# A change to a kernel

A Trainium2 kernel in raw Bass. Each change is traced through the code before it is run; then its result is given, and at the end why.

## The inputs

From the reference program:

~~~python
kernel_name = 'mk_prb_d1_jaxref_r8_b21353'
_drawn_inputs = setup_inputs
def setup_inputs(seed: int=0):
    np.random.seed(seed)
    _w = jnp.asarray
    def _L0_attn_setup():
        import jax, jax.numpy as jnp
        import numpy as np
        import math
        N_EMBED = 256
        N_HEAD = 16
        HEAD_DIM = N_EMBED // N_HEAD // 2
        LAYER = 2
        LAMBDA_INIT = 0.8 - 0.6 * math.exp(-0.3 * (LAYER - 1))
        B, T = (2, 256)
        EPS = 1e-05
        def _causal_sdpa(q, k, v):
            Tq = q.shape[2]
            scale = 1.0 / math.sqrt(q.shape[-1])
            scores = jnp.einsum('bhqd,bhkd->bhqk', q, k) * scale
            mask = jnp.tril(jnp.ones((Tq, Tq), dtype=bool))
            scores = jnp.where(mask, scores, -jnp.inf)
            probs = jax.nn.softmax(scores, axis=-1)
            return jnp.einsum('bhqk,bhkv->bhqv', probs, v)
        key = jax.random.key(seed)
        ks = jax.random.split(key, 7)
        s = 1.0 / math.sqrt(N_EMBED)
        return {'x': jax.random.normal(ks[0], (B, T, N_EMBED), dtype=jnp.float32), 'Wqkv': jax.random.normal(ks[1], (N_EMBED, 3 * N_EMBED), dtype=jnp.float32) * s, 'Wproj': jax.random.normal(ks[2], (N_EMBED, N_EMBED), dtype=jnp.float32) * s, 'lambda_q1': jax.random.normal(ks[3], (HEAD_DIM,), dtype=jnp.float32) * 0.1, 'lambda_k1': jax.random.normal(ks[4], (HEAD_DIM,), dtype=jnp.float32) * 0.1, 'lambda_q2': jax.random.normal(ks[5], (HEAD_DIM,), dtype=jnp.float32) * 0.1, 'lambda_k2': jax.random.normal(ks[6], (HEAD_DIM,), dtype=jnp.float32) * 0.1}
    _L0_attn_in = _L0_attn_setup()
    def _L0_ffn_setup():
        import jax, jax.numpy as jnp
        import numpy as np
        BF16 = jnp.bfloat16
        E4M3 = jnp.float8_e4m3fn
        FEATURES = 256
        HIDDEN = 1024
        B, S = (4, 256)
        def _qdot(x, w, out_dtype=BF16):
            return jnp.dot(x.astype(E4M3), w.astype(E4M3), preferred_element_type=out_dtype)
        key = jax.random.key(seed)
        k1, k2, k3 = jax.random.split(key, 3)
        x = jax.random.normal(k1, (B, S, FEATURES), dtype=BF16)
        w_gating = jax.random.normal(k2, (2, FEATURES, HIDDEN), dtype=jnp.float32) / np.sqrt(FEATURES)
        w_linear = jax.random.normal(k3, (HIDDEN, FEATURES), dtype=jnp.float32) / np.sqrt(HIDDEN)
        return {'x': x, 'w_gating': w_gating, 'w_linear': w_linear}
    _L0_ffn_in = _L0_ffn_setup()
    _d = {'L0_attn_x': _L0_attn_in['x'], 'L0_attn_Wqkv': _L0_attn_in['Wqkv'], 'L0_attn_Wproj': _L0_attn_in['Wproj'], 'L0_attn_lambda_q1': _L0_attn_in['lambda_q1'], 'L0_attn_lambda_k1': _L0_attn_in['lambda_k1'], 'L0_attn_lambda_q2': _L0_attn_in['lambda_q2'], 'L0_attn_lambda_k2': _L0_attn_in['lambda_k2'], 'L0_ffn_w_gating': _L0_ffn_in['w_gating'], 'L0_ffn_w_linear': _L0_ffn_in['w_linear']}
    _x0 = _d['L0_attn_x']
    _d['L0_attn_x'] = jax.random.normal(jax.random.fold_in(jax.random.key(seed), 1), (1, 1024, 256), dtype=_x0.dtype)
    del _x0
    return _d
def setup_inputs(seed=0):
    import zlib
    import numpy as np
    out = dict(_drawn_inputs(seed))
    spreads = {}
    factors = {'L0_attn_lambda_k1': 41.885, 'L0_attn_lambda_q2': 6.881, 'L0_attn_lambda_k2': 4.014}
    for name, (base, spread) in spreads.items():
        noise = np.random.default_rng([zlib.crc32(name.encode()), seed]).standard_normal(out[name].shape)
        drawn = base * np.exp(spread * noise) if base else spread * noise
        out[name] = jnp.asarray(drawn.astype(out[name].dtype))
    for name, factor in factors.items():
        out[name] = (out[name] * factor).astype(out[name].dtype)
    return out
~~~

## The kernel

This version passes the check below. Parts that the changes do not touch are left out, as marked.

~~~python
import math
from contextlib import ExitStack
import concourse.bass as bass
from concourse import mybir
ALU = mybir.AluOpType
ACT = mybir.ActivationFunctionType
AX_X = mybir.AxisListType.X
F32 = mybir.dt.float32
BF16 = mybir.dt.bfloat16
FP8 = mybir.dt.float8e4
I32 = mybir.dt.int32
F32R = mybir.dt.float32r
P = 128
T = 1024
C = 256
TB = T // P
KC = C // P
HEADS = 16
DK = 8
DV = 16
HG = 4
J = 4
BR = 2
GROUPS = HG * BR
HID = 1024
HC = HID // P
HALF = 512
NPART = 3
VW = 32
RING = 4
EPS = 1e-5
LAMBDA_INIT = 0.8 - 0.6 * math.exp(-0.3)
SCALE = 1.0 / math.sqrt(DK)
NEG = -3.0e38
ROOT_SCALE = 1.0 / (DV * (1.0 - LAMBDA_INIT) ** 2)
MARGIN = 1.02
SAFE = 40.0
CHUNKS = [
    [(0, 4, 0)], [(3, 1, 384), (1, 3, 128)], [(2, 2, 256), (6, 2, 768)], [(0, 4, 512)], [(4, 4, 512)],
    [(7, 1, 896), (5, 3, 640)], [(1, 4, 512)], [(2, 4, 512)], [(3, 4, 512)],
]
DIAGONALS = {0: [0], 1: [0, 128], 2: [0, 256], 4: [0], 5: [0, 128]}
NC = len(CHUNKS)
ITEMS = NC * J
PER_UNIT = 3
STEPS = ITEMS // PER_UNIT
UNITS = GROUPS * STEPS
BRANCH = HG * STEPS
KEPT = 6
STACKS = 4
MIXED, LAST = 2, 8
QK_UNITS = [(0, 0), (1, 0), (0, 1), (1, 1), (2, 0), (3, 0), (2, 1), (3, 1)]
FFN = [(h, c + s * HC // 2) for s in range(2) for h in range(2) for c in range(HC // 2)]
PAIR = [2, 1, 0, 2, 1, 3, 0, 2, 1, 3, 0, 2, 1, 3, 0, 2]
QK_BANK = (4, 5, 0, 1)
NORM_BANK = (7, 7)
V_BANK = (6, 7, 6, 7)
WARM_UP, KEEP_UP = 10, 3
Y_BANK = (7, 7, 0, 0, 2, 2, 3, 4)
V_AT = {0: (1, 2), 1: (3,), 2: (4,), 3: (5,), 4: (6,), 5: (7,)}
QK_AT = {8: (4, 0, 0, 256), 9: (4, 0, 256, 256), 13: (4, 1, 0, 512), 17: (5, 0, 0, 512), 20: (5, 1, 0, 256),
         21: (5, 1, 256, 256), 25: (6, 0, 0, 512), 29: (6, 1, 0, 512), 32: (7, 0, 0, 256), 33: (7, 0, 256, 256),
         37: (7, 1, 0, 512)}
NORM_AT = 41
DOWN_AT = {44: (0, 0, 4), 45: (0, 4, 8), 49: (1, 0, 8), 53: (2, 0, 8), 56: (3, 0, 4), 57: (3, 4, 8), 64: (4, 0, 8),
           67: (5, 0, 4), 68: (5, 4, 8), 75: (6, 0, 8), 78: (7, 0, 4), 79: (7, 4, 8)}
REST_AT, Y_AT = 83, 87
def last_unit(chunk):
    return (chunk * J + J - 1) // PER_UNIT
def wide_first(c):
    return sorted(range(len(CHUNKS[c])), key=lambda p: -CHUNKS[c][p][1])
def due(g, c):
    late = ((5, 5), (5, 5), (5, 5), (5, 5), (5, 4), (4, 3), (3, 3), (3, 2))[g][c >= 6]
    return g * STEPS + last_unit(c) + late
def diagonals_until(g, c):
    return g * len(DIAGONALS) + sorted(DIAGONALS).index(c) + 1
class Own:
    def __init__(self, eng, sem):
        self.eng, self.sem, self.n = eng, sem, 0
    def mark(self, ins):
        ins.then_inc(self.sem, 1)
        self.n += 1
    def wait(self):
        self.eng.wait_ge(self.sem, self.n)
    def step(self, ins):
        self.mark(ins)
        self.wait()
def diff_attention_ffn_kernel(nc, x, w_qkv, w_proj, lq1, lk1, lq2, lk2, w_gating, w_linear, out):
    x_rows = x[0].rearrange("(b p) c -> p b c", p=P)
    out_rows = out[0].rearrange("(b p) c -> p b c", p=P)
    with ExitStack() as ctx:
        def sb(name, shape, dt):
            return ctx.enter_context(nc.sbuf_tensor(name, shape, dt))
        def sem(name):
            return ctx.enter_context(nc.semaphore(name))
        ps = ctx.enter_context(nc.psum_tensor("ps", [P, 8, HALF], F32))
        probs = sb("probs", [P, KEPT * J, HALF], F32)
        arena = probs[:, :, :].rearrange("p s u -> p (s u)")
        taken = [0]
        def early(words):
            at = taken[0]
            taken[0] += words
            assert taken[0] <= KEPT * J * HALF
            return arena[:, at:at + words]
        w_gate = early(2 * KC * HID).rearrange("p (g k h) -> p g k h", g=2, k=KC)
        w_lin = early(HC * C).rearrange("p (c n) -> p c n", c=HC)
        xn = early(TB * C).rearrange("p (b c) -> p b c", b=TB)
# ... lines 108 to 117 left out
        hidden = area8[:, 0:8 * T].rearrange("p (c t) -> p c t", c=HC)
        x8 = area8[:, 8 * T:10 * T].rearrange("p (k t) -> p k t", k=KC)
        w_gate8 = area8[:, 10 * T:14 * T].rearrange("p (g k h) -> p g k h", g=2, k=KC)
        w_lin8 = area8[:, 14 * T:16 * T].rearrange("p (c n) -> p c n", c=HC)
        w_q = sb("w_q", [P, KC, 3 * C], F32)
        causal = sb("causal", [P, T], BF16)
        o_t = sb("o_t", [P, 2, 16, VW], F32)
        attn1 = sb("attn1", [P, HG, 32, DV], F32)
        squares = sb("squares", [P, 4, T], BF16)
        out_t = squares[:, :, :].rearrange("p i t -> p (i t)").bitcast(F32).rearrange("p (h t) -> p h t", h=2)
        xn_t = sb("xn_t", [P, KC, T], F32)
        fin = xn_t[:, :, :].rearrange("p k t -> p (k t)").rearrange("p (b g d) -> p b g d", b=32, g=HG)
        x_sb = sb("x_sb", [P, TB, C], F32)
        w_p = sb("w_p", [P, 2, C], F32)
        ffn = sb("ffn", [P, TB // 2, HALF], BF16)
        parts = sb("parts", [P, 4, 2, T], F32R)
        parts_f32 = parts[:, :, :, :].bitcast(F32)
        attn2 = parts_f32[:, 0, 0, 0:256].rearrange("p (b d) -> p b d", d=DV)
        square = parts_f32[:, 0, 0, 256:512].rearrange("p (b d) -> p b d", d=DV)
        q_st = sb("q_st", [P, STACKS, T], F32R)
        k_st = sb("k_st", [P, STACKS, T], F32R)
        v_all = sb("v_all", [P, HG, TB, J * VW], F32)
        ident = sb("ident", [P, P], F32)
        picks = sb("picks", [P, BR, 32], BF16)
        stats = sb("stats", [P, TB, 6], F32)
        mean_var = sb("mean_var", [P, TB, 2], F32)
        rstd = sb("rstd", [P, 4, TB], F32)
        lam_in = sb("lam_in", [P, 4, DK], F32)
        lam_w = sb("lam_w", [P, 16], F32)
        lam_junk = sb("lam_junk", [P, 2, DK], F32)
        neg_lam = sb("neg_lam", [P, 1], F32)
        eps = sb("eps", [P, 1], F32)
        root_eps = sb("root_eps", [P, 1], F32)
        norm_most = sb("norm_most", [P, BR, 6], F32)
        bounds = sb("bounds", [P, 2, 32], F32)
        shift = sb("shift", [P, BR, 2, GROUPS], F32)
        flag = sb("flag", [1, 2], I32)
        r_sum = sb("r_sum", [P, 32], F32)
        newton = sb("newton", [P, 4, HG * 32], F32)
        halved = sb("halved", [P, HG * 32], I32)
        max_now = sb("max_now", [P, TB, J], F32)
        max_all = sb("max_all", [P, TB, HG * J], F32)
        max_parts = squares[0:HG * J, 0:NPART, :]
        m_now = sb("m_now", [P, 2, T], BF16)
        ones = sb("ones", [P, P], BF16)
        m_dram = nc.dram_tensor("m_parts", [BR, HG * J, NPART, T], BF16, kind="Internal").ap()
        x_in = [sem(f"x_in{b}") for b in range(TB // 2)]
        wg_in = [sem(f"wg_in{n}") for n in range(4)]
        wq_in, wv_in, wl_in, wp_in, lam_in_s = (sem(n) for n in (
            "wq_in", "wv_in", "wl_in", "wp_in", "lam_in_s"))
        ident_set, causal_set, v_ones, ones_set, picks_set = (sem(n) for n in (
            "ident_set", "causal_set", "v_ones", "ones_set", "picks_set"))
        eps_set = sem("eps_set")
        dve_own, pool_own, dve_general0, dve_went_on = (sem(n) for n in (
            "dve_own", "pool_own", "dve_general0", "dve_went_on"))
        dve_general = [dve_general0, sem("dve_general1")]
        var_ready, root_ready, moved_ready, even_ready, odd_ready, xt_ready, xt_out, x8_ready = (sem(n) for n in (
            "var_ready", "root_ready", "moved_ready", "even_ready", "odd_ready", "xt_ready", "xt_out", "x8_ready"))
        qk_ready, hi_ready, low_ready, v_ready, v_out = (sem(n) for n in (
            "qk_ready", "hi_ready", "low_ready", "v_ready", "v_out"))
        w8_ready, wl8_ready, up_ready, gelu_ready, hidden_ready, down_ready, ffn_out, res_ready = (sem(n) for n in (
            "w8_ready", "wl8_ready", "up_ready", "gelu_ready", "hidden_ready", "down_ready", "ffn_out", "res_ready"))
        dots_ready, lam_exp = sem("dots_ready"), sem("lam_exp")
        squared, norms_ready, norms_taken = (sem(n) for n in ("squared", "norms_ready", "norms_taken"))
        norms_moved, shift_low = sem("norms_moved"), sem("shift_low")
        flag_ready, shift_ready = sem("flag_ready"), sem("shift_ready")
        st_in = [sem(f"stack{g}_in") for g in range(GROUPS)]
        full_ready, one_ready, row_scores, row_taken, max_ready, max_t, max_split, m_written = (
            [sem(f"{n}{br}") for br in range(BR)] for n in (
                "full_ready", "one_ready", "row_scores", "row_taken", "max_ready", "max_t", "max_split", "m_written"))
        m_in = [[sem(f"m_in{br}_{s}") for s in range(2)] for br in range(BR)]
        scores_ready, exp_done, masked = sem("scores_ready"), sem("exp_done"), sem("masked")
        o_ready, o_taken = sem("o_ready"), sem("o_taken")
        ms_ready, rms_ready, out_t_ready, y_ready, y_added, y_copied, y_out = (sem(n) for n in (
            "ms_ready", "rms_ready", "out_t_ready", "y_ready", "y_added", "y_copied", "y_out"))
        block = ctx.enter_context(nc.Block())
        @block.sync
        def _(sp):
            sp.dma_start(x_sb[:, 0, :], x_rows[:, 0, :]).then_inc(x_in[0], 16)
            sp.dma_start(w_q[:, :, 0:C], w_qkv[:, 0:C].rearrange("(k p) c -> p k c", p=P)).then_inc(wq_in, 16)
            sp.dma_start(x_sb[:, 4:6, :], x_rows[:, 4:6, :]).then_inc(x_in[2], 16)
            for n in range(4):
                cols = slice(n // 2 * HALF, (n // 2 + 1) * HALF)
                sp.dma_start(w_gate[:, n % 2, :, cols], w_gating[n % 2, :, cols].rearrange("(k p) h -> p k h", p=P)
                             ).then_inc(wg_in[n], 16)
            sp.dma_start(w_q[:, :, C:3 * C], w_qkv[:, C:3 * C].rearrange("(k p) c -> p k c", p=P)).then_inc(wv_in, 16)
            for n, v in enumerate((lq1, lk1, lq2, lk2)):
                sp.dma_start(lam_in[:, n, :], v.partition_broadcast(P)).then_inc(lam_in_s, 16)
            sp.dma_start(w_lin, w_linear.rearrange("(c p) n -> p c n", p=P)).then_inc(wl_in, 16)
            for j in range(J):
                for e in range(2):
                    sp.dma_start(w_p[32 * j + 16 * e:32 * j + 16 * e + 16, :, :],
                                 w_proj.rearrange("(p e j d) n -> e j d p n", p=2, e=2, j=J)[e, j]
                                 ).then_inc(wp_in, 16)
            def stack(g):
                br, hg = g // HG, g % HG
                for c in range(4):
                    sp.dma_start(q_st[c:P:4, g % STACKS, :].bitcast(F32),
                                 parts_f32[32 * hg:32 * hg + 32, 2 * br, c % 2, :]).then_inc(st_in[g], 16)
                    sp.dma_start(k_st[c:P:4, g % STACKS, :].bitcast(F32),
                                 parts_f32[32 * hg:32 * hg + 32, 2 * br + 1, c // 2, :]).then_inc(st_in[g], 16)
            def maxima(g):
                br, hg = g // HG, g % HG
                for j in range(J):
                    sp.dma_start(m_now[32 * j:32 * j + NPART, g % 2, :], m_dram[br, hg * J + j]
                                 ).then_inc(m_in[br][g % 2], 16)
            def second(i):
                sp.wait_ge(scores_ready, STEPS * (i + 1))
                sp.wait_ge(low_ready, 8)
                stack(HG + i)
            sp.wait_ge(low_ready, 4)
            for g in range(STACKS):
                stack(g)
# ... lines 231 to 265 left out
        def _(pool):
# ... lines 267 to 282 left out
            def square_of(u):
                i, h = QK_UNITS[u]
                cols = slice(h * HALF, (h + 1) * HALF)
                pool.wait_ge(hi_ready, u + 1)
                pool.tensor_tensor(squares[:, i, cols], parts_f32[:, i, 0, cols], parts_f32[:, i, 0, cols], ALU.mult
                                   ).then_inc(squared, 1)
            def gate_part(n):
                pool.wait_ge(wg_in[n], 16)
                cols = slice(n // 2 * HALF, (n // 2 + 1) * HALF)
                for k in range(KC):
                    pool.tensor_copy(w_gate8[:, n % 2, k, cols], w_gate[:, n % 2, k, cols], saturate=False
                                     ).then_inc(w8_ready, 1)
            pool.wait_ge(even_ready, TB // 2)
            gate_part(0)
            gate_part(1)
            for u in range(4):
                square_of(u)
            gate_part(2)
            gate_part(3)
            pool.wait_ge(wl_in, 16)
            pool.tensor_copy(w_lin8, w_lin, saturate=False).then_inc(wl8_ready, 1)
            pool.memset(ones[:, :], 1.0).then_inc(ones_set, 1)
            pool.memset(root_eps[:, :], EPS * ROOT_SCALE * DV).then_inc(eps_set, 1)
            own.step(pool.memset(causal[:, :], 0.0))
            pool.affine_select(out=causal[:, T - P:T], in_=causal[:, T - P:T], pattern=[[-1, P]],
                               compare_op=ALU.is_ge, fill=NEG, base=0, channel_multiplier=1
                               ).then_inc(causal_set, 1)
            def mask(g, c):
                starts = DIAGONALS[c]
                at = (g * NC + c) % KEPT * J
                pool.wait_ge(exp_done, g * STEPS + last_unit(c) + 1)
                heads = probs[:, at:at + J, :]
                if len(starts) == 1:
                    blocks, pattern = heads[:, :, 0:P], [[0, J], [1, P]]
                else:
                    blocks = heads[:, :, 0:2 * starts[1]].rearrange("p j (k s) -> p j k s", k=2)[:, :, :, 0:P]
                    pattern = [[0, J], [0, 2], [1, P]]
                pool.affine_select(out=blocks, in_=blocks, pattern=pattern, compare_op=ALU.is_ge,
                                   fill=0.0, base=0, channel_multiplier=-1).then_inc(masked, 1)
            def residual(b):
                pool.wait_ge(ffn_out, b + 1)
                both = x_sb[:, 2 * b:2 * b + 2, :].rearrange("p b c -> p (b c)")
                pool.tensor_tensor(both, both, ffn[:, b, :], ALU.add).then_inc(res_ready, 1)
            for g in range(GROUPS):
                for c in sorted(DIAGONALS):
                    mask(g, c)
                    if (g, c) in ((1, 2), (1, 5), (2, 5), (3, 0)):
                        square_of(4 + ((1, 2), (1, 5), (2, 5), (3, 0)).index((g, c)))
                    if (g, c) in ((4, 4), (5, 2), (6, 0), (6, 5)):
                        residual(((4, 4), (5, 2), (6, 0), (6, 5)).index((g, c)))
        @block.scalar
        def _(act):
            act.dma_start(x_sb[:, 1, :], x_rows[:, 1, :]).then_inc(x_in[0], 16)
            for b in (2, 6):
                act.dma_start(x_sb[:, b:b + 2, :], x_rows[:, b:b + 2, :]).then_inc(x_in[b // 2], 16)
            def root(i):
                act.wait_ge(var_ready, 2 * i + 2)
                act.activation(rstd[:, 1, 2 * i:2 * i + 2], mean_var[:, 2 * i:2 * i + 2, 1], ACT.Sqrt, bias=eps[:, 0:1]
                               ).then_inc(root_ready, 1)
            def odd_block(i):
                b = 2 * i + 1
                act.wait_ge(moved_ready, i + 1)
                act.activation(xn[:, b, :], x_sb[:, b, :], ACT.Identity, bias=rstd[:, 3, b:b + 1],
                               scale=rstd[:, 2, b:b + 1]).then_inc(odd_ready, 1)
            def turned(i):
                act.wait_ge(xt_ready, i + 1)
                act.activation(xn_t[:, :, i * C:(i + 1) * C], ps[:, i, :].rearrange("p (k n) -> p k n", k=KC), ACT.Copy
                               ).then_inc(xt_out, 1)
            def upper(u):
                i, h = QK_UNITS[u]
                act.wait_ge(qk_ready, u + 1)
                act.activation(parts[:, i, 0, h * HALF:(h + 1) * HALF], ps[:, QK_BANK[u], :], ACT.Copy
                               ).then_inc(hi_ready, 1)
            act.wait_ge(eps_set, 1)
            act.activation(lam_w[:, 7:8], eps[:, 0:1], ACT.Sqrt)
            root(0)
            odd_block(0)
            turned(0)
            root(1)
            odd_block(1)
            root(2)
            turned(1)
            odd_block(2)
            root(3)
            turned(2)
            odd_block(3)
            upper(0)
            act.activation(lam_w[:, 6:7], rstd[:, 1, 0:1], ACT.Gelu_apprx_tanh)
            upper(1)
            upper(2)
            upper(3)
            def move_longest(u):
                act.activation(norm_most[0:32, 0, u:u + 1], norm_most[32 * u:32 * u + 32, 0, 0:1], ACT.Copy
                               ).then_inc(norms_moved, 1)
            def move_shift(u):
                act.activation(shift[32 * u:32 * u + 32, 0, 1, :], shift[0:32, 0, 1, :], ACT.Copy).then_inc(shift_ready, 1)
            for n in range(len(FFN)):
                act.wait_ge(up_ready, n + 1)
                if n >= RING:
                    act.wait_ge(hidden_ready, n - RING + 1)
                act.activation(gated[:, n % RING, :], ps[:, 2 * PAIR[n], :], ACT.Gelu_apprx_tanh
                               ).then_inc(gelu_ready, 1)
                if n == 4:
                    act.wait_ge(norms_taken, 1)
                if 4 <= n < 7:
                    move_longest(n - 3)
                if n == 12:
                    act.wait_ge(shift_low, 1)
                if 12 <= n < 15:
                    move_shift(n - 11)
            act.wait_ge(dots_ready, 2)
            act.activation(lam_w[:, 2:4], lam_w[:, 0:2], ACT.Exp).then_inc(lam_exp, 1)
            for n in range(UNITS):
                br, hg, at = n // BRANCH, n // STEPS % HG, n * PER_UNIT % (KEPT * J)
                if n % BRANCH == 0:
                    act.wait_ge(shift_ready, 3 * (br + 1))
                if n * PER_UNIT < KEPT * J and at + PER_UNIT > KEPT * J - 2:
                    act.wait_ge(hidden_ready, len(FFN))
                act.wait_ge(scores_ready, n + 1)
                for e in range(1 if n < UNITS - 1 else 2):
                    cols = slice(e * C, (e + 1) * C) if n == UNITS - 1 else slice(0, HALF)
                    act.activation(probs[:, at:at + PER_UNIT, cols], ps[:, 3 * (n % 2):3 * (n % 2) + 3, cols],
                                   ACT.Exp, bias=shift[:, br, 1, hg * BR + br:hg * BR + br + 1], scale=SCALE
                                   ).then_inc(exp_done, 1)
            def whole(b):
                act.wait_ge(y_ready, 4 if b == 6 else 1)
                at = C if b == 1 else 0
                act.activation(y[:, b, :], ps[:, Y_BANK[b], at:at + C], ACT.Copy).then_inc(y_copied, 1)
            act.activation(newton[:, 1, 112:113], newton[:, 0, 0:1], ACT.Sqrt)
            for b in (0, 1):
# ... lines 413 to 418 left out
        class Bound:
            def __init__(self, dve, own, br):
                self.dve, self.own, self.br = dve, own, br
                self.most, self.bounds_t = norm_most[0:32, br, :], bounds[0:32, 1, :]
            def units(self):
                self.dve.wait_ge(norms_ready, self.br + 1)
                self.dve.tensor_reduce(norm_most[:, self.br, 0:1], ps[:, NORM_BANK[self.br], :], AX_X, ALU.max
                                       ).then_inc(norms_taken, 1)
            def gather(self):
                self.dve.wait_ge(norms_taken, self.br + 1)
                for u in range(1, 4):
                    self.own.mark(self.dve.tensor_copy(self.most[:, u:u + 1],
                                                       norm_most[32 * u:32 * u + 32, self.br, 0:1]))
                self.own.wait()
            def longest(self):
                most = self.most
                self.own.step(self.dve.tensor_tensor(most[:, 0:2], most[:, 0:2], most[:, 2:4], ALU.max))
            def heads(self):
                dve, most = self.dve, self.most
                self.own.step(dve.tensor_tensor(most[:, 4:5], most[:, 0:1], most[:, 1:2], ALU.add))
                self.own.step(dve.tensor_scalar(bounds[0:32, 0, :], most[:, 4:5].broadcast_to([32, 32]), -0.5 * MARGIN,
                                                None, ALU.mult))
            def all_heads(self):
                dve, most, bounds_t = self.dve, self.most, self.bounds_t
                self.own.step(dve.transpose(bounds_t, bounds[0:32, 0, :]))
                self.own.step(dve.tensor_reduce(most[0:1, 5:6], bounds_t[0:1, :], AX_X, ALU.min))
            def path(self):
                dve, most, br = self.dve, self.most, self.br
                self.own.step(dve.tensor_scalar(most[0:1, 5:6], most[0:1, 5:6], -SAFE / SCALE, -1.0, ALU.is_ge, ALU.mult))
                dve.tensor_scalar(flag[0:1, br:br + 1], most[0:1, 5:6], 1.0, 1.0 + br, ALU.add, ALU.mult
                                  ).then_inc(flag_ready, 1)
            def bias(self):
                dve, br = self.dve, self.br
                self.own.step(dve.tensor_reduce(shift[0:32, br, 0, :], self.bounds_t.rearrange("p (g j) -> p g j", j=J),
                                                AX_X, ALU.min))
                return dve.tensor_scalar(shift[0:32, br, 1, :], shift[0:32, br, 0, :], SCALE, -SAFE, ALU.mult, ALU.max)
            def spread(self):
                for u in range(1, 4):
                    self.dve.tensor_copy(shift[32 * u:32 * u + 32, self.br, 1, :], shift[0:32, self.br, 1, :]
                                         ).then_inc(shift_ready, 1)
        @block.vector
        def _(dve):
            own = Own(dve, dve_own)
            def stats_of(b):
                dve.wait_ge(x_in[b // 2], 32 if b < 2 else 16)
                own.mark(dve.bn_stats(stats[:, b, :], x_sb[:, b, :]))
            def spread_of(i):
                own.wait()
                for b in range(2 * i, 2 * i + 2):
                    dve.bn_aggr(mean_var[:, b, :], stats[:, b, :]).then_inc(var_ready, 1)
            def even_block(i):
                b = 2 * i
                dve.wait_ge(root_ready, i + 1)
                own.step(dve.reciprocal(rstd[:, 2, b:b + 2], rstd[:, 1, b:b + 2]))
                dve.scalar_tensor_tensor(rstd[:, 3, b + 1:b + 2], mean_var[:, b + 1, 0:1], -1.0, rstd[:, 2, b + 1:b + 2],
                                         ALU.mult, ALU.mult).then_inc(moved_ready, 1)
                dve.tensor_scalar(xn[:, b, :], x_sb[:, b, :], mean_var[:, b, 0:1], rstd[:, 2, b:b + 1],
                                  ALU.subtract, ALU.mult).then_inc(even_ready, 1)
            stats_of(0)
            stats_of(1)
            spread_of(0)
            even_block(0)
            stats_of(2)
            stats_of(3)
            spread_of(1)
            stats_of(4)
            even_block(1)
            stats_of(5)
            spread_of(2)
            stats_of(6)
            even_block(2)
            stats_of(7)
            spread_of(3)
            even_block(3)
            def turned(i):
                dve.wait_ge(xt_ready, i + 1)
                dve.tensor_copy(xn_t[:, :, i * C:(i + 1) * C], ps[:, i, :].rearrange("p (k n) -> p k n", k=KC)
                                ).then_inc(xt_out, 1)
            def rest(u, bank):
                i, h = QK_UNITS[u]
                cols = slice(h * HALF, (h + 1) * HALF)
                dve.wait_ge(hi_ready, u + 1)
                dve.tensor_tensor(parts[:, i, 1, cols], ps[:, bank, :], parts_f32[:, i, 0, cols], ALU.subtract
                                  ).then_inc(low_ready, 1)
            def x_to_fp8(h):
                dve.wait_ge(xt_out, 2 * (h + 1))
                dve.tensor_copy(x8[:, :, h * HALF:(h + 1) * HALF], xn_t[:, :, h * HALF:(h + 1) * HALF],
                                saturate=False).then_inc(x8_ready, 1)
            x_to_fp8(0)
            rest(0, QK_BANK[0])
            turned(3)
            rest(1, QK_BANK[1])
            x_to_fp8(1)
            rest(2, QK_BANK[2])
            rest(3, QK_BANK[3])
            bound0 = Bound(dve, own, 0)
            for n, (h, c) in enumerate(FFN):
                dve.wait_ge(gelu_ready, n + 1)
                dve.tensor_tensor(hidden[:, c, h * HALF:(h + 1) * HALF], ps[:, 2 * PAIR[n] + 1, :],
                                  gated[:, n % RING, :], ALU.mult, saturate=False).then_inc(hidden_ready, 1)
                if n == 2:
                    bound0.units()
                if n == 7:
                    dve.wait_ge(norms_moved, 3)
                    bound0.longest()
                if n == 8:
                    bound0.heads()
                if n == 9:
                    bound0.all_heads()
                if n == 10:
                    bound0.bias().then_inc(shift_low, 1)
                if n == 11:
                    bound0.path()
                if n == 13:
                    dve.wait_ge(lam_in_s, 64)
                    for m in range(2):
                        dve.tensor_tensor_reduce(out=lam_junk[:, m, :], in0=lam_in[:, 2 * m, :],
                                                 in1=lam_in[:, 2 * m + 1, :], scale=1.0, scalar=0.0, op0=ALU.mult,
                                                 op1=ALU.add, accum_out=lam_w[:, m:m + 1]).then_inc(dots_ready, 1)
            def maxima(br):
                mine = Own(dve, dve_general[br])
                dve.wait_ge(causal_set, 1)
                dve.wait_ge(wl8_ready, 1)
                if br == 0:
                    dve.wait_ge(hidden_ready, len(FFN))
                else:
                    dve.wait_ge(exp_done, BRANCH)
                    dve.wait_ge(o_taken, 2 * HG)
                    dve.wait_ge(norms_taken, 2)
                    dve.wait_ge(low_ready, 8)
                for i in range(2):
                    dve.tensor_tensor(full[:, i, :], parts_f32[:, 2 * br + i, 0, :], parts_f32[:, 2 * br + i, 1, :],
                                      ALU.add).then_inc(full_ready[br], 1)
                dve.wait_ge(full_ready[br], 2)
                dve.sem_inc(row_taken[br], 2)
                with dve.Fori(0, HG) as i:
# ... lines 555 to 581 left out
            def take(g, h):
                dve.wait_ge(o_ready, 2 * g + h + 1)
                dve.transpose(o_t[:, h, :, :].rearrange("p b w -> p (b w)"), ps[:, 6, :]).then_inc(o_taken, 1)
            def divide(g, h):
                b = slice(16 * h, 16 * h + 16)
                attn = attn1[:, g, b, :] if g < HG else attn2
                dve.wait_ge(o_taken, 2 * g + h + 1)
                own.step(dve.reciprocal(r_sum[:, b], o_t[:, h, :, DV]))
                own.step(dve.tensor_tensor(attn, o_t[:, h, :, 0:DV],
                                           r_sum[:, b].unsqueeze(2).broadcast_to([P, 16, DV]), ALU.mult))
            ms, root, ms_sum, u = (newton[:, n, :] for n in range(4))
            def differ(i, h):
                b = slice(16 * h, 16 * h + 16)
                divide(HG + i, h)
                own.step(dve.scalar_tensor_tensor(attn1[:, i, b, :], attn2, neg_lam[:, 0:1], attn1[:, i, b, :],
                                                  ALU.mult, ALU.add))
                own.step(dve.tensor_tensor(square, attn1[:, i, b, :], attn1[:, i, b, :], ALU.mult))
            def sum_squares(i, h):
                s = slice(32 * i + 16 * h, 32 * i + 16 * h + 16)
                return dve.tensor_reduce(ms_sum[:, s], square, AX_X, ALU.add)
            def difference(i, h):
                differ(i, h)
                return sum_squares(i, h)
            def mean_of(i, h):
                s = slice(32 * i + 16 * h, 32 * i + 16 * h + 16)
                own.step(dve.tensor_scalar(ms[:, s], ms_sum[:, s], ROOT_SCALE, EPS * ROOT_SCALE * DV, ALU.mult, ALU.add))
            def inverse_root(s):
                own.step(dve.tensor_scalar(halved[:, s], ms.bitcast(I32)[:, s], 1, None, ALU.logical_shift_right))
                own.step(dve.tensor_scalar(root.bitcast(I32)[:, s], halved[:, s], -1.0, float(0x5F3759DF),
                                           ALU.mult, ALU.add))
                for _ in range(3):
                    own.step(dve.scalar_tensor_tensor(ms_sum[:, s], root[:, s], -0.5, root[:, s], ALU.mult, ALU.mult))
                    own.step(dve.tensor_tensor(u[:, s], ms_sum[:, s], ms[:, s], ALU.mult))
                    own.step(dve.scalar_tensor_tensor(root[:, s], u[:, s], 1.5, root[:, s], ALU.add, ALU.mult))
            def scale_by_root(i, b):
                n = b.stop - b.start
                s = slice(32 * i + b.start, 32 * i + b.stop)
                own.step(dve.tensor_tensor(fin[:, b, i, :], attn1[:, i, b, :],
                                           root[:, s].unsqueeze(2).broadcast_to([P, n, DV]), ALU.mult))
            def turn_back(p, first, n):
                dve.transpose(out_t[:, p, 32 * first:32 * (first + n)],
                              fin[:, first:first + n, 2 * p:2 * p + 2, :].rearrange("p b g d -> p b (g d)")
                              ).then_inc(out_t_ready, 1)
            def values_in(b):
                dve.wait_ge(v_ready, b // 2 + 1)
                for e in range(2):
                    dve.tensor_copy(v_all[:, :, b + e, :].rearrange("p g (j w) -> p g j w", j=J)[:, :, :, 0:DV],
                                    ps[:, V_BANK[b // 2], e * C:(e + 1) * C].rearrange(
                                        "p (g j d) -> p g j d", g=HG, j=J)).then_inc(v_out, 1)
            def split(u):
                i, h = QK_UNITS[u]
                dve.wait_ge(qk_ready, u + 1)
                dve.tensor_copy(parts[:, i, 0, h * HALF:(h + 1) * HALF], ps[:, 7, :]).then_inc(hi_ready, 1)
                rest(u, 7)
            def down(b):
                dve.wait_ge(down_ready, b + 1)
                dve.tensor_copy(ffn[:, b, :], ps[:, 7, :]).then_inc(ffn_out, 1)
            def keep(i, h):
                take(i, h)
                divide(i, h)
# ... lines 642 to 721 left out
            for b in (2, 4):
                dve.wait_ge(y_ready, b // 2 + 1)
                dve.tensor_tensor(y[:, b:b + 2, :].rearrange("p b c -> p (b c)"), ps[:, Y_BANK[b], :],
                                  x_sb[:, b:b + 2, :].rearrange("p b c -> p (b c)"), ALU.add).then_inc(y_added, 1)
            dve.wait_ge(y_ready, 5)
            dve.tensor_tensor(y[:, 7, :], ps[:, Y_BANK[7], 0:C], x_sb[:, 7, :], ALU.add).then_inc(y_added, 1)
        @block.tensor
        def _(pe):
            pe.wait_ge(ident_set, 1)
            def transposes(i):
                for e in range(2):
                    pe.wait_ge((even_ready, odd_ready)[e], i + 1)
                    for k in range(KC):
                        ins = pe.transpose(ps[:, i, k * C + e * P:k * C + (e + 1) * P],
                                           xn[:, 2 * i + e, k * P:(k + 1) * P], ident[:, :])
                ins.then_inc(xt_ready, 1)
            for _ in range(WARM_UP):
                pe.matmul(ps[:, 7, 0:P], ident[:, :], ident[:, :], start=True, stop=True)
            def by_quarters(bank, at, left, right, start, stop):
                for q in range(0, P, 32):
                    ins = pe.matmul(ps[q:q + 32, bank, at:at + right.shape[-1]], left[:, q:q + 32], right, start=start,
                                    stop=stop, skip_group_check=True)
                return ins
            def queries_keys(u, bank, k, at, wide):
                i, h = QK_UNITS[u]
                if i >= 2:
                    return by_quarters(bank, at, w_q[:, k, i * P:(i + 1) * P],
                                       xn_t[:, k, h * HALF + at:h * HALF + at + wide], k == 0 and at == 0, k == KC - 1)
                return pe.matmul(ps[:, bank, at:at + wide], w_q[:, k, i * P:(i + 1) * P],
                                 xn_t[:, k, h * HALF + at:h * HALF + at + wide], start=(k == 0 and at == 0), stop=(k == KC - 1),
                                 skip_group_check=True)
            def project_values(b):
                if b == 0:
                    pe.wait_ge(wv_in, 16)
                for k in range(KC):
                    ins = by_quarters(V_BANK[b // 2], b % 2 * C, xn_t[:, k, b * P:(b + 1) * P], w_q[:, k, 2 * C:3 * C],
                                      k == 0, k == KC - 1)
                if b % 2 == 1:
                    ins.then_inc(v_ready, 1)
            def norms(br):
                for u in range(4):
                    i, h = QK_UNITS[4 * br + u]
                    ins = pe.matmul(ps[32 * u:32 * u + 32, NORM_BANK[br], :], picks[:, br, :],
                                    squares[:, i, h * HALF:(h + 1) * HALF], start=True, stop=True, skip_group_check=True)
                ins.then_inc(norms_ready, 1)
            transposes(0)
            for _ in range(KEEP_UP):
                pe.matmul(ps[:, 7, 0:P], ident[:, :], ident[:, :], start=True, stop=True)
            pe.wait_ge(wq_in, 16)
            for i in range(4):
                pe.wait_ge(xt_out, i + 1)
                first = i // 2 * 2
                for u in (first, first + 1):
                    for k in range(KC):
                        ins = queries_keys(u, QK_BANK[u], k, i % 2 * C, C)
                    if i % 2 == 1:
                        ins.then_inc(qk_ready, 1)
                    if u == first and i < 3:
                        transposes(i + 1)
            for n, (h, c) in enumerate(FFN):
                pe.wait_ge(w8_ready, 4 if c < HC // 2 else 8)
                pe.wait_ge(x8_ready, h + 1)
                if n == 0:
                    pe.wait_ge(low_ready, 2)
                elif n == 1:
                    pe.wait_ge(xt_out, 4)
                elif n == 2:
                    pe.wait_ge(low_ready, 4)
                elif n == 5:
                    pe.wait_ge(norms_taken, 1)
                else:
                    pe.wait_ge(hidden_ready, max(m for m in range(n) if PAIR[m] == PAIR[n]) + 1)
                if n == 4:
                    pe.wait_ge(picks_set, BR)
                    pe.wait_ge(squared, 4)
                    norms(0)
                for g in range(2):
                    for k in range(KC):
                        ins = pe.matmul(ps[:, 2 * PAIR[n] + g, :], w_gate8[:, g, k, c * P:(c + 1) * P],
                                        x8[:, k, h * HALF:(h + 1) * HALF], start=(k == 0), stop=(k == KC - 1))
                ins.then_inc(up_ready, 1)
            def beside(n):
                for b in V_AT.get(n, ()):
                    if b in (4, 6):
                        pe.wait_ge(v_out, b - 2)
                    project_values(b)
                if n in QK_AT:
                    u, k, at, wide = QK_AT[n]
                    if n == min(QK_AT):
                        pe.wait_ge(v_out, TB)
                    elif (k, at) == (0, 0):
                        pe.wait_ge(low_ready, u)
                    ins = queries_keys(u, 7, k, at, wide)
                    if k == KC - 1 and at + wide == HALF:
                        ins.then_inc(qk_ready, 1)
                if n == NORM_AT:
                    pe.wait_ge(squared, 8)
                    pe.wait_ge(low_ready, 8)
                    norms(1)
                if n in DOWN_AT:
                    b, first, end = DOWN_AT[n]
                    if n == min(DOWN_AT):
                        pe.wait_ge(wl8_ready, 1)
                        pe.wait_ge(norms_taken, 2)
                    if b >= 2 and b % 2 == 0 and first == 0:
                        pe.wait_ge(ffn_out, b // 2)
                    for c in range(first, end):
                        ins = by_quarters(7, (b % 2) * C, hidden[:, c, b * P:(b + 1) * P], w_lin8[:, c, :],
                                          c == 0, c == HC - 1)
                    if end == HC and b % 2 == 1:
                        ins.then_inc(down_ready, 1)
            def row_maxima(br):
                pe.wait_ge(full_ready[br], 2)
                with pe.Fori(0, HG) as i:
                    for j in range(J):
                        pe.wait_ge(one_ready[br], i * J + j + 1)
                        for b in range(TB):
                            w = j * TB + b
                            pe.wait_ge(row_taken[br], i * (J * TB) + w + 1)
                            for h in range(b // 4 + 1):
                                n = min(HALF, P * (b + 1) - h * HALF)
                                ins = pe.matmul(ps[:, 2 * (w % 2) + h, 0:n], full[:, 0, b * P:(b + 1) * P],
                                                k_one[:, h * HALF:h * HALF + n], start=True, stop=True)
                            ins.then_inc(row_scores[br], 1)
                pe.wait_ge(max_ready[br], HG)
                for b in range(TB):
# ... lines 848 to 880 left out
            def product(g, c, at, kb, wide, q0, start):
                slot = (g * NC + c) % KEPT * J
                for j in range(J):
                    ins = pe.matmul(ps[32 * j:32 * j + 32, 6, q0 % HALF:q0 % HALF + wide * P],
                                    v_all[:, g % HG, kb, 32 * j:32 * j + 32], probs[:, slot + j, at:at + wide * P],
                                    start=start, stop=False, skip_group_check=True)
                return ins
            def values(g, c):
                if c in DIAGONALS:
                    pe.wait_ge(masked, diagonals_until(g, c))
                else:
                    pe.wait_ge(exp_done, g * STEPS + last_unit(c) + 1)
                (kb, wide, q0), *more = CHUNKS[c]
# ... lines 894 to 903 left out
                if c in (MIXED, LAST):
                    ins.then_inc(o_ready, 1)
                elif more:
                    product(g, c, wide * P, *more[0], False)
            def second_half(g):
                first, (kb, wide, q0) = CHUNKS[MIXED]
                pe.wait_ge(o_taken, 2 * g + 1)
                product(g, MIXED, first[1] * P, kb, wide, q0, True)
            def project(b, p, start=False):
                at = b % 2 * C if b < 6 else 0
                return pe.matmul(ps[:, Y_BANK[b], at:at + C], out_t[:, p, b * P:(b + 1) * P], w_p[:, p, :],
                                 start=start, stop=(p == 1), skip_group_check=True)
            def residual(b, start=False):
                at = b % 2 * C if b in (0, 1) else 0
                pe.matmul(ps[:, Y_BANK[b], at:at + C], ident[:, :], x_sb[:, b, :], start=start, stop=False,
                          skip_group_check=True)
            def values_due(n, first, end):
                for g in range(first, end):
                    for c in range(NC):
                        if due(g, c) == n:
                            values(g, c)
                        if c == MIXED and due(g, c) + 1 == n:
                            second_half(g)
            def attention(br, general):
                n0 = br * BRANCH
                if br == 1 and general:
                    for n in range(n0, n0 + STEPS):
                        values_due(n, 0, HG)
                    row_maxima(1)
                elif general:
                    row_maxima(0)
                if br == 0:
                    pe.wait_ge(hidden_ready, 14)
                    project_values(0)
                for n in range(n0, n0 + BRANCH):
                    scores(n, general)
                    values_due(n, HG if general and br == 1 else 0, GROUPS)
                    beside(n)
                    if n == REST_AT:
# ... lines 943 to 973 left out
            def second_branch(general):
                attention(1, general)
                ending()
# ... lines 977 to 995 left out
_INS = ["L0_attn_x", "L0_attn_Wqkv", "L0_attn_Wproj", "L0_attn_lambda_q1", "L0_attn_lambda_k1",
        "L0_attn_lambda_q2", "L0_attn_lambda_k2", "L0_ffn_w_gating", "L0_ffn_w_linear"]
def kernel(**inputs):
# ... lines 999 to 1003 left out
    for name in _INS:
        a = np.ascontiguousarray(inputs[name])
        arrays[name] = a
        args.append(nc.dram_tensor(name, a.shape, mybir.dt.from_np(a.dtype), kind="ExternalInput").ap())
    out = nc.dram_tensor("out", (1, T, C), F32, kind="ExternalOutput").ap()
# ... lines 1009 to 1012 left out
~~~

## The check

Each version is built for the chip and then run in the instruction-level simulator with its race detector on. The run must end, and the outputs must be finite and agree with the reference within bounds. A version can fail by a data race, a semaphore race, a deadlock, NaN or inf, wrong values, a read of memory that it has not written, or a refusal by the build. The simulator fills memory that was never written with NaN and refuses most reads of bytes that still belong to an earlier tile.

## Change 1, to the kernel above

~~~diff
--- before.py
+++ after.py
@@ -51,9 +51,9 @@
 MIXED, LAST = 2, 8
 QK_UNITS = [(0, 0), (1, 0), (0, 1), (1, 1), (2, 0), (3, 0), (2, 1), (3, 1)]
 FFN = [(h, c + s * HC // 2) for s in range(2) for h in range(2) for c in range(HC // 2)]
-PAIR = [2, 1, 0, 2, 1, 3, 0, 2, 1, 3, 0, 2, 1, 3, 0, 2]
+PAIR = [2, 1, 3, 2, 1, 3, 0, 2, 1, 3, 0, 2, 1, 3, 0, 2]
 QK_BANK = (4, 5, 0, 1)
-NORM_BANK = (7, 7)
+NORM_BANK = (0, 7)
 V_BANK = (6, 7, 6, 7)
 WARM_UP, KEEP_UP = 10, 3
 Y_BANK = (7, 7, 0, 0, 2, 2, 3, 4)
@@ -171,8 +171,9 @@
         dve_own, pool_own, dve_general0, dve_went_on = (sem(n) for n in (
             "dve_own", "pool_own", "dve_general0", "dve_went_on"))
         dve_general = [dve_general0, sem("dve_general1")]
-        var_ready, root_ready, moved_ready, even_ready, odd_ready, xt_ready, xt_out, x8_ready = (sem(n) for n in (
-            "var_ready", "root_ready", "moved_ready", "even_ready", "odd_ready", "xt_ready", "xt_out", "x8_ready"))
+        var_ready, root_ready, moved_ready, even_ready, odd_ready, xt_ready, xt_out, first_out, x8_ready = (sem(n) for n in (
+            "var_ready", "root_ready", "moved_ready", "even_ready", "odd_ready", "xt_ready", "xt_out", "first_out",
+            "x8_ready"))
         qk_ready, hi_ready, low_ready, v_ready, v_out = (sem(n) for n in (
             "qk_ready", "hi_ready", "low_ready", "v_ready", "v_out"))
         w8_ready, wl8_ready, up_ready, gelu_ready, hidden_ready, down_ready, ffn_out, res_ready = (sem(n) for n in (
@@ -346,8 +347,11 @@
                                scale=rstd[:, 2, b:b + 1]).then_inc(odd_ready, 1)
             def turned(i):
                 act.wait_ge(xt_ready, i + 1)
-                act.activation(xn_t[:, :, i * C:(i + 1) * C], ps[:, i, :].rearrange("p (k n) -> p k n", k=KC), ACT.Copy
-                               ).then_inc(xt_out, 1)
+                if i == 0:
+                    act.activation(xn_t[:, 1, 0:C], ps[:, 0, C:2 * C], ACT.Copy).then_inc(xt_out, 1)
+                else:
+                    act.activation(xn_t[:, :, i * C:(i + 1) * C], ps[:, i, :].rearrange("p (k n) -> p k n", k=KC),
+                                   ACT.Copy).then_inc(xt_out, 1)
             def upper(u):
                 i, h = QK_UNITS[u]
                 act.wait_ge(qk_ready, u + 1)
@@ -481,6 +485,8 @@
             stats_of(2)
             stats_of(3)
             spread_of(1)
+            dve.wait_ge(xt_ready, 1)
+            dve.tensor_copy(xn_t[:, 0, 0:C], ps[:, 0, 0:C]).then_inc(first_out, 1)
             stats_of(4)
             even_block(1)
             stats_of(5)
@@ -501,6 +507,7 @@
                 dve.tensor_tensor(parts[:, i, 1, cols], ps[:, bank, :], parts_f32[:, i, 0, cols], ALU.subtract
                                   ).then_inc(low_ready, 1)
             def x_to_fp8(h):
+                dve.wait_ge(first_out, 1)
                 dve.wait_ge(xt_out, 2 * (h + 1))
                 dve.tensor_copy(x8[:, :, h * HALF:(h + 1) * HALF], xn_t[:, :, h * HALF:(h + 1) * HALF],
                                 saturate=False).then_inc(x8_ready, 1)
@@ -769,10 +776,15 @@
                 pe.matmul(ps[:, 7, 0:P], ident[:, :], ident[:, :], start=True, stop=True)
             pe.wait_ge(wq_in, 16)
             for i in range(4):
-                pe.wait_ge(xt_out, i + 1)
+                if i == 0:
+                    pe.wait_ge(first_out, 1)
+                else:
+                    pe.wait_ge(xt_out, i + 1)
                 first = i // 2 * 2
                 for u in (first, first + 1):
                     for k in range(KC):
+                        if (i, u, k) == (0, 0, 1):
+                            pe.wait_ge(xt_out, 1)
                         ins = queries_keys(u, QK_BANK[u], k, i % 2 * C, C)
                     if i % 2 == 1:
                         ins.then_inc(qk_ready, 1)
@@ -785,15 +797,14 @@
                     pe.wait_ge(low_ready, 2)
                 elif n == 1:
                     pe.wait_ge(xt_out, 4)
-                elif n == 2:
-                    pe.wait_ge(low_ready, 4)
-                elif n == 5:
+                elif n == 6:
                     pe.wait_ge(norms_taken, 1)
-                else:
+                elif n > 2:
                     pe.wait_ge(hidden_ready, max(m for m in range(n) if PAIR[m] == PAIR[n]) + 1)
                 if n == 4:
                     pe.wait_ge(picks_set, BR)
                     pe.wait_ge(squared, 4)
+                    pe.wait_ge(low_ready, 4)
                     norms(0)
                 for g in range(2):
                     for k in range(KC):
~~~

### Trace

1. The diff, hunk by hunk.
- Constants: `PAIR[2]` goes from 0 to 3, so FFN step 2 writes PSUM banks 6, 7 instead of 0, 1. `NORM_BANK[0]` goes from 7 to 0.
- Semaphores: new `first_out`.
- ScalarE `turned(0)`: copies only `ps[:, 0, C:2 * C]` to `xn_t[:, 1, 0:C]`, increments `xt_out`.
- VectorE: new `wait_ge(xt_ready, 1)` and copy of `ps[:, 0, 0:C]` to `xn_t[:, 0, 0:C]`, increments `first_out`.
- `x_to_fp8`: added `wait_ge(first_out, 1)`.
- TensorE query/key loop: i = 0 waits on `first_out`; (0, 0, 1) waits on `xt_out >= 1`.
- TensorE FFN loop: n = 2 has no bank wait; `norms_taken` moves from n = 5 to n = 6; `low_ready >= 4` moves to just before `norms(0)`.

2. Layout of bank 0 after `transposes(0)`. It writes columns `k * C + e * P` for k, e in 0..1: 0:128, 256:384, 128:256, 384:512. Columns 0:256 are k = 0, columns 256:512 are k = 1. The VectorE copy takes k = 0 into `xn_t[:, 0, 0:256]`, the ScalarE copy takes k = 1 into `xn_t[:, 1, 0:256]`. Both are [128, 256] fp32, PSUM to SBUF, legal on both engines. The data mapping equals the old rearranged copy.

3. Who writes before these reads? `ins.then_inc(xt_ready, 1)` sits on the last transpose, and matmuls complete in program order, so `xt_ready >= 1` means all of bank 0 is written. Both readers wait for it.

4. Are the two reads of bank 0 ordered against each other? ScalarE runs `root(0)`, `odd_block(0)`, then `turned(0)`: `act.wait_ge(xt_ready, 1)` and the read of `ps[:, 0, 256:512]`. Its earlier waits are `var_ready >= 2` and `moved_ready >= 1`, both raised by VectorE before the new copy. It never waits on `first_out`.
VectorE runs `stats_of(0)`, `stats_of(1)`, `spread_of(0)`, `even_block(0)`, `stats_of(2)`, `stats_of(3)`, `spread_of(1)`, then `dve.wait_ge(xt_ready, 1)` and the read of `ps[:, 0, 0:256]`. Its only earlier wait on ScalarE's compute is `root_ready >= 1`, raised by `root(0)`, before `turned(0)`. It does not wait on `xt_out` before the copy.
So one increment releases both engines, and both read bank 0 over all 128 partitions, all four quadrants.

5. Do disjoint columns, or read against read, make this safe? The Trainium skill, page "PSUM — Partial Sum Buffer", states that two different engines on one bank and quadrant at the same time raise the collision error, that a ScalarE read against a VectorE read counts, and that disjoint columns of the bank do not help; colliding readers mostly get wrong data. The old code had one reader for bank 0 here. The change creates an unordered pair of two engines in bank 0: a PSUM bank conflict, present on every schedule as a missing order, and likely overlapping in time because both start from the same increment.

6. Neighbours of the new VectorE copy, and deadlock. `xt_ready >= 1` needs `even_ready >= 1` (`even_block(0)`, earlier on VectorE) and `odd_ready >= 1` (`odd_block(0)`, needing `moved_ready >= 1`, also from `even_block(0)`). Neither depends on later VectorE work, so no cycle. The previous instruction is `bn_aggr` into `mean_var`, the next is `bn_stats` of `x_sb[:, 4]`; neither touches `xn_t` or bank 0. The same-engine read in `x_to_fp8(0)` is covered by `dve.wait_ge(first_out, 1)`.

7. Query/key loop, i = 0. u = 0, k = 0 reads `xn_t[:, 0, 0:256]` after `first_out >= 1`; k = 1 reads `xn_t[:, 1, 0:256]` after `xt_out >= 1`. The first increment of `xt_out` can only be ScalarE's `turned(0)`: `turned(1)` needs `transposes(1)`, issued after that wait. `transposes(1)` writes bank 1. i = 1 waits `xt_out >= 2`, i = 2 waits 3, i = 3 waits 4. At i = 2, u = 2 writes bank 0 (`QK_BANK[2]`), after both waits of i = 0, so both new readers have finished. `xt_out` still counts 4: three from ScalarE, `turned(3)` from VectorE, which needs `transposes(3)`, issued after `xt_out >= 3`. The counts are unambiguous.

8. FFN step 2 without a bank wait. Banks 6 and 7: before this point the printed users are the warm-up matmuls into `ps[:, 7, 0:P]`, on TensorE itself, with no reader. `norms(0)` no longer uses bank 7. No other engine is in these banks yet, so the removed wait has nothing to guard there.

9. The remaining FFN steps, with `PAIR = [2,1,3,2,1,3,0,2,...]`. n = 0: banks 4, 5 after `low_ready >= 2`. n = 1: banks 2, 3 after `xt_out >= 4`. n = 3: m = 0, `hidden_ready >= 1`. n = 4: m = 1, wait 2. n = 5: pair 3, m = 2, wait 3. n = 6: pair 0, special case. n = 9: m = 5, wait 6. n = 10: m = 6, wait 7. n = 15: m = 11, wait 12. Every `max` has a candidate, so the Python builds. `hidden_ready` follows `gelu_ready`, so both banks of a pair are free.

10. `norms(0)` into bank 0 at n = 4. Bank 0 held unit 2, read by `upper(2)` and `rest(2)`; `rest` waits `hi_ready >= 3`. `pe.wait_ge(low_ready, 4)` covers both, and also `rest(3)` on bank 1. `bound0.units()` reads bank 0 after `norms_ready >= 1`, at VectorE's n = 2. Is there a cycle? TensorE at n = 4 needs `hidden_ready >= 2`, raised at VectorE's n = 1, and `squared >= 4`, from GpSimd after `hi_ready`. Both come before `units()`. n = 5 needs `hidden_ready >= 3`, raised just before `units()`. n = 6 overwrites banks 0, 1 after `norms_taken >= 1`, the reduce's own completion. Meanwhile ScalarE's gelu reads banks 4, 6, 4, 2, 6, never bank 0 until n = 6. These lines hold.

11. Parts of `attention`, `scores`, `values`, `maxima`, `row_maxima` and `ending` are left out; `NORM_BANK[1]` and the last users of each pair (n = 12..15) are unchanged, and the finding does not rest on those lines.

12. Weighing. Counts, shapes and the moved FFN waits close. The one open fault is step 4: ScalarE's read of `ps[:, 0, C:2 * C]` and VectorE's read of `ps[:, 0, 0:C]`, same bank and quadrants, with no semaphore between them. It is met early, right after the first transposes, and no earlier fault was found. The uncertainty is whether the detector counts read against read within a bank; the hardware rule does. The forecast is a failure by PSUM bank conflict.

Verdict before the run: it fails with a data race (chance of passing: 14 in 100).

### Result

The version failed with a data race.

~~~text
PsumBankConflict: PSUM bank conflict (core 0): Activation READ(ps) and the earlier DVE READ(ps) both use PSUM bank 0, partitions 0-31, and nothing orders them: the earlier instruction is DVE instruction #12 and engine Activation is only synchronized with DVE instructions through #7.
Prior Instruction I-739 : DVE TensorCopy wait:S[xt_ready]>=1 out=[dt.float32@xn_t_set:[[2048, 128], [1, 256]]] in=[dt.float32@ps_set:[[4096, 128], [1, 256]]]  update:S[first_out]++1
Current Instruction I-431 : ACT Activation wait:S[xt_ready]>=1 out=[dt.float32@xn_t_set+1024:[[2048, 128], [1, 256]]] in=[dt.float32@ps_set+256:[[4096, 128], [1, 256]], 0, 1, 0] func=ActivationFunctionType.Copy  update:S[xt_out]++1
~~~

## Trying a fix

Steps 4 and 5 found this: Activation I-431 and DVE I-739, instruction #12, both read bank 0 after `xt_ready` 1, while Activation is synchronized only through DVE #7. One repair is to order the reads; waiting on `first_out` in `turned(0)` keeps the early k = 0 half.

~~~diff
--- before.py
+++ after.py
@@ -349,4 +349,5 @@
                 act.wait_ge(xt_ready, i + 1)
                 if i == 0:
+                    act.wait_ge(first_out, 1)
                     act.activation(xn_t[:, 1, 0:C], ps[:, 0, C:2 * C], ACT.Copy).then_inc(xt_out, 1)
                 else:
~~~

The wait puts ScalarE's read of bank 0 after the completion of VectorE's read. It closes no cycle: VectorE reaches its copy needing only `root(0)` and `odd_block(0)` from ScalarE, both earlier than `turned(0)`. Every count stays as it was. The remaining risk is a fault hidden behind the first one, in the moved FFN waits or in `norms(0)` on bank 0; steps 8 to 10 hold on the printed lines, so a pass is likely. Chance of passing: 91 in 100.

The patched version passed the check.

The run confirms the order. The patch cures the fault (not run on a chip) and gives up the overlap: ScalarE's read waits behind VectorE's copy. VectorE waiting for `xt_out` would also order them, but with k = 0 last. "needing only `root(0)` and `odd_block(0)` from ScalarE" omits ScalarE's earlier loads behind `x_in[0]` and `x_in[1]`. "steps 8 to 10 hold" is false for step 10's gelu list. The FFN hunks were not tested alone.

## Why change 1 failed

The deciding rule is in the Trainium skill, page "PSUM — Partial Sum Buffer": two engines may not access one bank and quadrant at once, reads against reads and disjoint columns included. In the original kernel `turned(0)` on ScalarE was the sole reader of bank 0 at this point. By that page a chip would be harmed whenever the two reads overlap, with a collision error and mostly wrong data.

The trace in hindsight. Steps 4 and 5 decided it, and their conclusions hold. Step 4's list of ScalarE's earlier waits leaves out `act.wait_ge(eps_set, 1)`, which does not order the two reads. One detail of step 10 is false: before n = 6 the gelu reads banks 4, 2, 6, 4, 2, 6, and the trace's list leaves out bank 2 of n = 1. Its conclusion, that the gelu does not read bank 0 until n = 6, stands. The result settles the doubt of step 12: the detector counts read against read within a bank. The patched version keeps every edit of the change, the `PAIR`, `NORM_BANK` and FFN wait edits included, which agrees in the simulator with the conclusions of steps 7 to 10. Step 8 rested on the printed users of banks 6 and 7, and step 11 set the left-out lines aside. The trace named no second fault, and the run showed none.

To carry over. When the evacuation of a PSUM region is split between ScalarE and VectorE, check whether both halves lie in one bank and quadrant. If they do, a shared wait on the producer is not enough: the two readers need an order between them, even at disjoint columns.
